# A change to a kernel

A Trainium2 kernel in Tile. Each change is traced through the code before it is run; then its result is given, and at the end why.

## The inputs

The reference program's inputs, by name, type and shape:

~~~text
x: float32 [1, 4096, 512]
ctx_1024: float32 [1, 3202, 512]
g_xattn: float32 [1]
g_ffn: float32 [1]
L0_xattn_w_sim: float32 [1536]
L0_xattn_b_sim: float32 [1]
L0_xattn_W_qv: float32 [2048, 512]
L0_xattn_b_qv: float32 [512]
L0_ffn_w_router: float32 [512, 8]
L0_ffn_b_router: float32 [8]
L0_ffn_w1: float32 [8, 512, 2048]
L0_ffn_b1: float32 [8, 2048]
L0_ffn_w2: float32 [8, 2048, 512]
L0_ffn_b2: float32 [8, 512]
~~~

## The kernel

This version passes the check below. Parts that the changes do not touch are left out, as marked.

~~~python
from contextlib import ExitStack
import concourse.bass as bass
from concourse import mybir, bass_isa
from concourse.masks import make_identity, make_upper_triangular
F32 = mybir.dt.float32
I32 = mybir.dt.int32
AF = mybir.ActivationFunctionType
ALU = mybir.AluOpType
AX = mybir.AxisListType
PSUM = bass.MemoryType.PSUM
DRAM = bass.MemoryType.DRAM
P = 128
EPS = 1e-5
EXP_FLOOR = -87.33654
def gated_layer(ctx, tc, x, x_t, ctxt, ctxt_t, ctxt_c, ctxt_r, g_xattn, g_ffn, w_sim, w_sim_r, b_sim, W_qv, W_qv_t, b_qv, b_qv_c, w_router, b_router, w1, b1, w2, b2, out):
    nc = tc.nc
    N, D = x.shape
    L = ctxt.shape[0]
    E, _, FF = w1.shape
    NT = N // P
    DC = D // P
    NF = FF // P
    CAP = max(1, int(1.25 * N / E))
    NST = CAP // P
    TG = 4 * P
    BW = D // 2 + E // 2
    B1 = D // 2 + E
    NG = N // TG
    assert NT * P == N and DC * P == D and NF * P == FF and NST * P == CAP and D == TG and L % 2 == 0 and NG * TG == N
    const = ctx.enter_context(tc.tile_pool(name="const", bufs=1))
    dram = ctx.enter_context(tc.tile_pool(name="dram", bufs=1, space=DRAM))
    ident = const.tile([P, P], F32, name="ident")
    make_identity(nc, ident)
    upper = const.tile([P, P], F32, name="upper")
    make_upper_triangular(nc, upper, val=1.0, diag=False)
    ones = const.tile([P, P], F32, name="ones")
    nc.vector.memset(ones, 1.0)
    neghalf = const.tile([P, 1], F32, name="neghalf")
    nc.gpsimd.memset(neghalf, -0.5)
    ws = const.tile([P, 3 * DC], F32, name="ws")
    nc.scalar.dma_start(ws, w_sim)
    NR = L % P
    wv = const.tile([P, 1 + NR, D], F32, name="wv")
    bsim = const.tile([P, 1], F32, name="bsim")
    nc.scalar.dma_start(bsim, b_sim.partition_broadcast(P))
    gx = const.tile([P, 1], F32, name="gx")
    nc.scalar.dma_start(gx, g_xattn.partition_broadcast(P))
    gf = const.tile([P, 1], F32, name="gf")
    nc.scalar.dma_start(gf, g_ffn.partition_broadcast(P))
    bqv = const.tile([P, D], F32, name="bqv")
# ... lines 51 to 53 left out
    qT_d = [dram.tile([P, DC, TG], F32, name=f"qT_d{g}", tag=f"qT_d{g}") for g in range(NG)]
    r_d = [dram.tile([P, 2, BW], F32, name=f"r_d{t}", tag=f"r_d{t}") for t in range(NT)]
    R = D + 4
    buf_d = dram.tile([E * CAP, R], F32, name="buf_d", tag="buf_d")
    hz = const.tile([P, NG, DC + 1], F32, name="hz")
    lmax = const.tile([P, NG], F32, name="lmax")
    hc = const.tile([P, DC], F32, name="hc")
    wrc = const.tile([P, DC, E], F32, name="wrc")
    nc.scalar.dma_start(wrc, w_router.rearrange("(c p) e -> p c e", p=P))
    we = const.tile([P, 4, DC, E], F32, name="we")
    sd = const.tile([P, NT], F32, name="sd")
    scales, normed = [], []
    def layernorm(sm, dst, src, t):
        st = sm.tile([P, 6], F32, name=f"st{t}", tag="st")
        with tc.issue_after(normed[-2]) if len(normed) > 1 else ExitStack():
            nc.vector.bn_stats(st, src)
        mv = sm.tile([P, 2], F32, name=f"mv{t}", tag="mv")
        nc.vector.bn_aggr(mv, st)
        rstd = sm.tile([P, 1], F32, name=f"rstd{t}", tag="rstd")
        ve = sm.tile([P, 1], F32, name=f"ve{t}", tag="ve")
# ... lines 74 to 80 left out
    def transposed(pool, src, name):
        ps = pool.tile([P, DC, P], F32, name=name, tag="tr")
        for c in range(DC):
            nc.tensor.transpose(ps[:, c, :], src[:, c * P : (c + 1) * P], ident)
        return ps
    NJ = L // (2 * P)
    LH = NJ * P
    LC = 2 * LH
    JH = NJ // 2
    PAIRS = [[j, j + 1] for j in range(0, NJ, 2)]
    assert NJ % 4 == 0 and LC + P + NR == L and 0 < NR <= 2
    with ExitStack() as s1:
        ee = s1.enter_context(tc.tile_pool(name="ee", bufs=1))
        kv = s1.enter_context(tc.tile_pool(name="kv", bufs=1))
        st = s1.enter_context(tc.tile_pool(name="st", bufs=5))
        sb = s1.enter_context(tc.tile_pool(name="sb1", bufs=1))
        sm = s1.enter_context(tc.tile_pool(name="sm1", bufs=2))
        ps_m = s1.enter_context(tc.tile_pool(name="ps_m1", bufs=6, space=PSUM))
        ps_tr = s1.enter_context(tc.tile_pool(name="ps_tr", bufs=2, space=PSUM))
        tt, ts, stt = nc.vector.tensor_tensor, nc.vector.tensor_scalar, nc.vector.scalar_tensor_tensor
        kt_d = [dram.tile([P, 7, 2, P], F32, name=f"kt_d{j}", tag=f"kt_d{j}") for j in range(NJ)]
        kc_d = dram.tile([P, 4, 2, P], F32, name="kc_d", tag="kc_d")
        KSLOT = {"1": 0, "2": 1, "7": 2, "4": 3, "5": 4, "6": 5, "3": 6}
        vs_d = [dram.tile([P, 4, JH, 256], F32, name=f"vs_d{i}", tag=f"vs_d{i}") for i in range(2)]
        vd_d = dram.tile([P, 256], F32, name="vd_d", tag="vd_d")
        wt_d = dram.tile([P, 8, DC, BW], F32, name="wt_d", tag="wt_d")
        bcol = kv.tile([P, DC], F32, name="bcol")
        nc.scalar.dma_start(bcol, b_qv_c)
        be = kv.tile([P, E], F32, name="be")
        E_t = []
        T_t = []
        def bank(name):
            return ps_m.tile([P, 2, 256], F32, name=name, tag="m")
        def diag_rows(dst, name, col):
            dg = sb.tile([P, 4, P], F32, name=f"dg{name}", tag="dg")
            tt(dg, ident.unsqueeze(1).to_broadcast([P, 4, P]), col.unsqueeze(2).to_broadcast([P, 4, P]), ALU.mult)
            return nc.tensor.matmul(dst, ones, dg.rearrange("p a b -> p (a b)"), start=True, stop=True)
        sw = kv.tile([P, 1 + NR], F32, name="sw")
        kr = kv.tile([P, NR], F32, name="kr")
        cr = kv.tile([P, DC, NR], F32, name="cr")
        nc.scalar.dma_start(cr, ctxt_r)
        live = {}
        queue = []
        mr_d = [dram.tile([2, 4, P], F32, name=f"mr_d{g}", tag=f"mr_d{g}") for g in range(NG)]
        eb_d = [dram.tile([1 + NR, 4, P], F32, name=f"eb_d{g}", tag=f"eb_d{g}") for g in range(NG)]
        def row_of(d):
            return d.flatten().partition_broadcast(P)
        def times_rows(q, dst, name):
            for k in range(1 + NR):
                junk = sb.tile([P, 4, P], F32, name=f"jq{name}_{k}", tag="dg").rearrange("p a b -> p (a b)")
                stt(junk, q, 1.0, wv[:, k, :], ALU.mult, ALU.mult, accum_out=dst[:, k : k + 1])
        def right_sums(g, qT, Qp):
            B11, B12, B21, B22 = (Qp[:, r : r + 2, c : c + 256] for r in (0, 2) for c in (0, 256))
            T1, T2, T4 = (sb.tile([P, 2, 256], F32, name=f"q{k}_{g}", tag=f"qt{k}") for k in (1, 2, 4))
            tt(T1, B12, B11, ALU.subtract)
            t2 = tt(T2, B22, T1, ALU.subtract)
            tt(B12, B22, B12, ALU.subtract)
            tt(T4, B21, T2, ALU.subtract)
            live[g] = {"qT": qT, "t2": t2, "B": {"1": B11, "6": T2, "7": B12, "5": T1, "2": B21, "4": T4, "3": B22}}
        def stage_a_first():
            qT = sb.tile([P, DC, TG], F32, name="qT0", tag="qT", bufs=2)
            Qp = sb.tile([P, DC, TG], F32, name="Qp0", tag="Qp")
            qs = []
            for t in range(4):
                q = sb.tile([P, D], F32, name=f"q{t}", tag="q" if t < 3 else "mb", bufs=3 if t < 3 else 1)
# ... lines 146 to 171 left out
        def left_rows(g, xw):
            tt(xw[:, :, 1:], xw[:, :, 1:], kr.unsqueeze(1).to_broadcast([P, 4, NR]), ALU.add)
            mr_ = sm.tile([P, 4], F32, name=f"mx{g}", tag="mxr")
            nc.vector.tensor_reduce(mr_, xw[:, :, 1:], AX.X, ALU.max)
            left[g] = xw, mr_
        def stage_a_rest(qs):
            w23 = sb.tile([P, 2, D], F32, name="w23", tag="vs", bufs=2)
            with tc.issue_after(queue[-1].ins):
                nc.sync.dma_start(w23.rearrange("p k d -> p (k d)"), w_sim_r[D:].partition_broadcast(P))
            for r in range(NR):
                junk = sb.tile([P, 4, P], F32, name=f"jk{r}", tag="dg").rearrange("p a b -> p (a b)")
# ... lines 183 to 185 left out
            xw = sm.tile([P, 4, 1 + NR], F32, name="xw0", tag="xw")
# ... lines 187 to 190 left out
            ps = ps_tr.tile([P, DC, P], F32, name="wrps", tag="tr")[:, 0, :E]
# ... lines 192 to 196 left out
            dg = sb.tile([P, 4, P], F32, name="dgb", tag="dg")
            for c in range(DC):
                ts(dg[:, c, :], ones, bcol[:, c : c + 1], None, ALU.mult)
            ps = ps_tr.tile([P, DC, P], F32, name="beps", tag="tr")[:, 0, :E]
# ... lines 201 to 203 left out
        def router_weights():
            parts = [[], [], [], []]
            a = sb.tile([P, DC, TG], F32, name="wq1", tag="hqT")
            parts[1].append((a, 0, D))
            a = sb.tile([P, 4, 2, BW], F32, name="wq2", tag="xr").rearrange("p a b c -> p (a b c)")[:, : DC * D]
            parts[2].append((a.rearrange("p (c f) -> p c f", c=DC), 0, D))
            for i, k in enumerate((2, 4)):
                parts[0].append((sb.tile([P, DC, 256], F32, name=f"wq0_{i}", tag=f"hs{k}"), i * 256, 256))
            for c in range(DC):
                t2 = ee.tile([P, 2, 256], F32, name=f"wq3_{c}", tag=f"T2{c}").rearrange("p a b -> p (a b)")
# ... lines 214 to 218 left out
            def products(ps, ks):
                for k in ks:
                    for a, f0, n in parts[k]:
                        for f in range(n // P):
                            for d in range(DC):
                                yield nc.tensor.matmul(
                                    ps[:, k, (f0 // P) + f, :], a[:, d, f * P : (f + 1) * P], wrc[:, d, :],
                                    start=k == ks[0] and f0 == 0 and f == 0 and d == 0, stop=d == DC - 1,
                                    skip_group_check=True,
                                )
            return products
        def behind(mm, products, n):
            for _ in range(n):
                with tc.issue_after(mm.ins):
                    mm = next(products, mm)
            return mm
        def stage_n(g):
            mv = sm.tile([P, 4, 2], F32, name=f"mv4_{g}", tag="mv4")
            xw = sm.tile([P, 4, 1 + NR], F32, name=f"xw{g}", tag="xw")
            mr = sm.tile([P, 2, 4], F32, name=f"mr{g}", tag="mr")
            mrb = sb.tile([P, 2, TG], F32, name=f"mrb{g}", tag="vc" if g > 1 else "hs1", bufs=2 if g > 1 else 1)
            for i in range(4):
                t = 4 * g + i
                q = sb.tile([P, D], F32, name=f"q{t}", tag="q", bufs=3)
                with tc.issue_after(queue[-1].ins):
                    nc.sync.dma_start(q, x[t * P : (t + 1) * P, :])
                st_ = sm.tile([P, 6], F32, name=f"st{t}", tag="st")
                nc.vector.bn_stats(st_, q)
                nc.vector.bn_aggr(mv[:, i, :], st_)
                times_rows(q, xw[:, i, :], t)
            ve = sm.tile([P, 4], F32, name=f"ve4_{g}", tag="ve4")
            nc.gpsimd.tensor_scalar(ve, mv[:, :, 1], EPS, None, ALU.add)
            nc.gpsimd.tensor_tensor(mr[:, 1, :], ve, neghalf.to_broadcast([P, 4]), ALU.pow)
            nc.gpsimd.tensor_copy(mr[:, 0, :], mv[:, :, 0])
            nc.gpsimd.dma_start(mr_d[g].rearrange("k i p -> p k i"), mr)
            nc.gpsimd.dma_start(mrb, row_of(mr_d[g]))
            nc.gpsimd.tensor_tensor(sd[:, 4 * g : 4 * g + 4], ve, mr[:, 1, :], ALU.mult)
            return mrb, mr, xw
        def stage_w(g, mr, xw):
            shape = [P, 4, 1 + NR]
            ms = sm.tile(shape, F32, name=f"ms{g}", tag="ms")
            tt(ms, mr[:, 0, :].unsqueeze(2).to_broadcast(shape), sw.unsqueeze(1).to_broadcast(shape), ALU.mult)
            tt(xw, xw, ms, ALU.subtract)
            tt(xw, xw, mr[:, 1, :].unsqueeze(2).to_broadcast(shape), ALU.mult)
            left_rows(g, xw)
        def load_queries(g):
            qT = sb.tile([P, DC, TG], F32, name=f"qT{g}", tag="qT", bufs=2)
            with tc.issue_after(queue[-1].ins):
                nc.sync.dma_start(qT, x_t[:, :, g * TG : (g + 1) * TG])
            return qT
        def stage_a(g, qT, mrb, last, exp):
            with tc.issue_after(last.ins):
                tt(qT, qT, mrb[:, 0, :].unsqueeze(1).to_broadcast([P, DC, TG]), ALU.subtract)
            tt(qT, qT, mrb[:, 1, :].unsqueeze(1).to_broadcast([P, DC, TG]), ALU.mult)
            Qp = sb.tile([P, DC, TG], F32, name=f"Qp{g}", tag="Qp")
            with tc.issue_after(exp.ins):
                for c in range(DC):
                    nc.scalar.activation(
                        Qp[:, c, :], qT[:, c, :], AF.Identity,
                        scale=ws[:, 2 * DC + c : 2 * DC + c + 1], bias=ws[:, DC + c : DC + c + 1],
                    )
                nc.scalar.dma_start(qT_d[g], qT)
            right_sums(g, qT, Qp)
        def build(j):
            kt = st.tile([P, 7, 2, P], F32, name=f"ktb{j}", tag="st")
            queue.append(nc.sync.dma_start(kt[:, 0:4].rearrange("p a b w -> p (a b) w"), ctxt_t[:, j, :, :]))
            A11, A12, A21, A22, S1, S2, S4 = (kt[:, k, :, :] for k in range(7))
            with tc.issue_after(live["norm"].ins if j < 2 else live[0]["t2"].ins):
                tt(S1, A21, A22, ALU.add)
                tt(S2, S1, A11, ALU.subtract)
            with tc.issue_after(live[0]["t2"].ins):
                tt(S4, A12, S2, ALU.subtract)
                tt(A21, A11, A21, ALU.subtract)
            return kt
        def build_rest():
            kc = st.tile([P, 4, 2, P], F32, name="kcb", tag="st")
            queue.append(nc.sync.dma_start(kc[:, 0:2].rearrange("p a b w -> p (a b) w"), ctxt_c))
            tt(kc[:, 2], kc[:, 0], kc[:, 1], ALU.add)
            nc.scalar.mul(kc[:, 3], kc[:, 0], -1.0)
            return kc
        def rows_of_pair(j):
            vc = st.tile([P, 2, D], F32, name=f"vc{j}", tag="st")
            with tc.issue_after(queue[-1].ins):
                if j < NJ:
                    rows = ctxt[:LC, :].rearrange("(h j p) d -> p h j d", h=2, p=P)[:, :, j, :]
                    queue.append(nc.sync.dma_start(vc, rows))
                else:
                    queue.append(nc.sync.dma_start(vc[:, 0, :], ctxt[LC : LC + P, :]))
            return vc
        def left_sums(name, vc, dst):
            vs = sb.tile([P, 4, 256], F32, name=f"vs{name}", tag="vs", bufs=2)
            A11, A21, A12, A22 = (vc[:, h, c : c + 256] for h in range(2) for c in (0, 256))
            tt(vs[:, 0, :], A21, A22, ALU.add)
            tt(vs[:, 1, :], vs[:, 0, :], A11, ALU.subtract)
            tt(vs[:, 2, :], A11, A21, ALU.subtract)
            total = tt(vs[:, 3, :], A12, vs[:, 1, :], ALU.subtract)
            nc.gpsimd.dma_start(dst, vs)
            return total
        def build_values(j, vc):
            return left_sums(f"v{j}", vc, vs_d[j // JH][:, :, j % JH, :])
        def build_rest_values(vc):
            vd = sb.tile([P, 256], F32, name="vd", tag="vs", bufs=2)
            tt(vd, vc[:, :256], vc[:, 256:], ALU.subtract)
            nc.gpsimd.dma_start(vd_d, vd)
        def build_weights(c):
            vc = sb.tile([P, 2, 2, BW], F32, name=f"wc{c}", tag="vc", bufs=2)
            for h in range(2):
                with tc.issue_after(queue[-1].ins):
                    nc.sync.dma_start(
                        vc[:, h, :, :256],
                        W_qv[(h + 1) * D + c * P : (h + 1) * D + (c + 1) * P, :].rearrange("p (j d) -> p j d", j=2),
                    )
            nc.vector.tensor_copy(vc[:, :, :, 256:], we[:, 1:3, c, :].rearrange("p h (j e) -> p h j e", j=2))
            nc.gpsimd.dma_start(wt_d[:, 0:4, c, :], vc.rearrange("p h j d -> p (h j) d"))
            B11, B12, B21, B22 = (vc[:, h, j, :] for h in range(2) for j in range(2))
            wt = sb.tile([P, 4, BW], F32, name=f"wt{c}", tag="vs", bufs=2)
            tt(wt[:, 0, :], B12, B11, ALU.subtract)
            tt(wt[:, 1, :], B22, wt[:, 0, :], ALU.subtract)
            tt(wt[:, 2, :], B22, B12, ALU.subtract)
            tt(wt[:, 3, :], B21, wt[:, 1, :], ALU.subtract)
            nc.gpsimd.dma_start(wt_d[:, 4:, c, :], wt)
        def load_keys(g, j):
            kt = st.tile([P, 7, 2, P], F32, name=f"kt{g}_{j}", tag="st")
            queue.append(nc.sync.dma_start(kt, kt_d[j]))
            return kt
        def load_rest(g):
            kc = st.tile([P, 4, 2, P], F32, name=f"kc{g}", tag="st")
            queue.append(nc.sync.dma_start(kc, kc_d))
            return kc
        def load_values(g, p, i, rest):
            vt = st.tile([P, JH + 1, 256], F32, name=f"vt{g}_{p}_{i}".replace(", ", "_"), tag="st")
# ... lines 350 to 360 left out
        def rest_of(c):
            return ctxt[LC : LC + P, c : c + 256]
        def chain(name, prod, done):
            def tmp(k):
                return sb.tile([P, 2, 256], F32, name=f"{k}{name}", tag=k)
# ... lines 366 to 388 left out
        def stage_s(g):
            B = live[g]["B"]
            M = sb.tile([P, 2, 2, 256], F32, name=f"M{g}", tag="M")
# ... lines 392 to 396 left out
            for jj, js in enumerate(PAIRS):
# ... lines 398 to 405 left out
                e = ee.tile([P, 2, 2, 2, 256], F32, name=f"E{g}_{jj}", tag=f"E{jj}")
                E_t.append(e)
                def prod(ps, p, start, stop):
                    for jl, j in enumerate(js):
                        for k in range(2):
                            nc.tensor.matmul(
                                ps[:, jl, :], kts[j][:, KSLOT[p], k, :], B[p][:, k, :],
                                start=start and jl == 0 and k == 0, stop=stop and k == 1, skip_group_check=True,
                            )
                e_add = chain(f"s{g}_{jj}", prod, lambda i, j: e[:, j, i, :, :])
                if g == 0:
                    for j in js:
                        nc.scalar.dma_start(kt_d[j], kts[j])
                if g == 0 and jj == 2:
                    with tc.issue_after(e_add.ins):
                        stage_a_rest(first_qs)
                if g == 0 and jj == 3:
                    live[g]["we"] = router_weights()
                if g == 1:
                    with tc.issue_after(e_add.ins):
                        if live["then"]:
                            live["then"].pop(0)()
                        if 0 < jj <= DC:
                            build_weights(jj - 1)
                if jj == 4 and 0 < g < NG - 1:
                    ahead[g + 1] = stage_n(g + 1)
                if jj == 0:
                    tt(M, e[:, :, 0], e[:, :, 1], ALU.max)
                else:
# ... lines 435 to 437 left out
            for i, terms in enumerate((((0, "1"), (1, "2")), ((2, "3"), (3, "7")))):
                for a, p in terms:
                    for k in range(2):
                        mm = nc.tensor.matmul(
                            ps[:, i, :], kc[:, a, k, :], B[p][:, k, :],
                            start=i == 0 and a == 0 and k == 0, stop=a % 2 == 1 and k == 1, skip_group_check=True,
# ... lines 444 to 446 left out
            ec = ee.tile([P, 2, 256], F32, name=f"Ec{g}", tag="Ec")
# ... lines 448 to 450 left out
            tt(M[:, :, 0, :], M[:, :, 0, :], ec, ALU.max)
            beside = iter(())
            if g == 0:
                pw = bank("we").rearrange("p a b -> p (a b)")[:, : 4 * DC * E]
                pw = pw.rearrange("p (k c e) -> p k c e", k=4, c=DC)
                beside = live[g]["we"](pw, [1, 2, 0, 3])
                live[g]["pw"] = pw
            mm = behind(mm, beside, 12)
            ps = ps_tr.tile([P, 4, P], F32, name=f"mps{g}", tag="tr")
            for i in range(4):
                with tc.issue_after(mm.ins):
                    mm = nc.tensor.transpose(ps[:, i, :], M[:, i // 2, 0, (i % 2) * P : (i % 2 + 1) * P], ident)
            mm = behind(mm, beside, 12)
            mt = sm.tile([P, 4], F32, name=f"mt{g}", tag="mt")
            nc.vector.tensor_reduce(mt, ps, AX.X, ALU.max)
            tt(mt, mt, left[g][1], ALU.max)
            ps = ps_tr.tile([P, 4, P], F32, name=f"mbps{g}", tag="tr").rearrange("p a b -> p (a b)")
            with tc.issue_after(mm.ins):
                mm = diag_rows(ps, f"m{g}", mt)
            live[g]["beside"], live[g]["mm"] = beside, behind(mm, beside, 24)
            m = sm.tile([P, 4], F32, name=f"m{g}", tag="mm")
            xw = left.pop(g)[0]
            live[g]["xw"] = xw
            stt(m, xw[:, :, 0], bsim, mt, ALU.add, ALU.add)
            tt(xw[:, :, 1:], xw[:, :, 1:], mt.unsqueeze(2).to_broadcast([P, 4, NR]), ALU.subtract)
            m1 = sm.tile([P, 1], F32, name=f"m1{g}", tag="m1")
            nc.vector.tensor_reduce(m1, m, AX.X, ALU.max)
            nc.gpsimd.partition_all_reduce(lmax[:, g : g + 1], m1, P, bass_isa.ReduceOp.max)
            nl = sm.tile([P, 1], F32, name=f"nl{g}", tag="nl")
            nc.gpsimd.tensor_scalar(nl, lmax[:, g : g + 1], -1.0, None, ALU.mult)
            live[g]["m"], live[g]["nl"] = m, nl
            mb = sb.tile([P, 2, 256], F32, name=f"mb{g}", tag="mb")
            nc.scalar.copy(mb.rearrange("p a b -> p (a b)"), ps)
            live[g]["mt"], live[g]["mb"] = mt, mb
        def stage_e(g, first):
# ... lines 486 to 490 left out
            def powers(e, m):
                live[g]["last"] = tt(e, e, m, ALU.subtract)
                live[g]["exp"] = nc.scalar.activation(e, e, AF.Exp)
                done.append(live[g]["exp"])
                if len(done) == 5:
                    with tc.issue_after(done[-1].ins):
                        pooled(g)
            def sums(lr, jj, SM):
                if jj:
                    tt(SM, E_t[0][:, lr] if jj == 1 else SM, E_t[jj][:, lr], ALU.add)
            def close(lr, SM):
                tt(SM[:, 0], SM[:, 0], SM[:, 1], ALU.add)
                tt(mb[:, lr, :], SM[:, 0, 0, :], SM[:, 0, 1, :], ALU.add)
                tt(mb[:, lr, :], mb[:, lr, :], ec[:, lr, :], ALU.add)
# ... lines 505 to 509 left out
            for lr in range(2):
                SM = sb.tile([P, 2, 2, 256], F32, name=f"SM{g}_{lr}", tag="M")
                for jj in range(n_jj + 1):
# ... lines 513 to 519 left out
                    if jj:
                        sums(lr, jj - 1, SM)
                        if lr and not first:
                            if jj == 1:
                                continue
                            for k in ([0, 1] if jj == 2 else [jj - 1]):
                                e = E_t[k]
                                t2 = ee.tile([P, 2, 256], F32, name=f"T2{g}_{k}", tag=f"T2{k}")
# ... lines 528 to 531 left out
        def stage_v(g, early, between):
            E, T = list(E_t), list(T_t)
            hqT = sb.tile([P, DC, TG], F32, name=f"hqT{g}", tag="hqT")
# ... lines 535 to 537 left out
            def product(ps, what, right, start=True, stop=True, rest=None, right_c=None):
                for i in range(2):
                    vt = load_values(g, what, i, rest)
                    js = list(range(i * JH, (i + 1) * JH)) + ([NJ] if i and rest is not None else [])
                    for j in js:
                        for b in range(2):
                            nc.tensor.matmul(
                                ps[b], vt[:, j - i * JH, b * P : (b + 1) * P], right(j) if j < NJ else right_c,
                                start=start and j == 0 and b == 0, stop=stop and i == 1 and j == js[-1],
                                skip_group_check=True,
                            )
            if g == 0:
                beside, mm = v["beside"], v["mm"]
                ps = [bank(f"vv{b}") for b in range(DC)]
                for j in range(NJ + 1):
                    vc = rows_of_pair(j)
                    for h in range(2 if j < NJ else 1):
                        for b in range(DC):
                            with tc.issue_after(mm.ins):
                                mm = nc.tensor.matmul(
                                    ps[b], vc[:, h, b * P : (b + 1) * P], E[j // 2][:, :, h, j % 2, :] if j < NJ else ec,
                                    start=j == 0 and h == 0, stop=j == NJ, skip_group_check=True,
                                )
                            mm = behind(mm, beside, 1)
                    with tc.issue_after(v["last"].ins):
                        if j < NJ:
                            total = build_values(j, vc)
                        else:
                            build_rest_values(vc[:, 0, :])
                    if j == 2:
                        with tc.issue_after(v["last"].ins):
                            nc.vector.tensor_copy(we, v["pw"])
                    if j == 3:
                        with tc.issue_after(v["last"].ins):
                            ahead[1] = stage_n(1)
                    if j == 5:
                        early()
                    if j == 8:
                        v["sums"] = total
                assert next(beside, 0) == 0
# ... lines 578 to 580 left out
            else:
                def right(lr, h):
                    return lambda j: E[j // 2][:, lr, h, j % 2, :]
                def right_t(j):
                    return T[j // 2][:, j % 2, :]
                def one(name):
                    ps = bank(f"{name}v{g}")
                    return ps, [ps[:, b, :] for b in range(2)]
                def tmp(k):
                    return sb.tile([P, 2, 256], F32, name=f"{k}v{g}", tag=k)
                def out(i, j):
                    return hqT[:, 2 * i : 2 * i + 2, j * 256 : (j + 1) * 256]
# ... lines 593 to 623 left out
            def rest_rows():
                for c in (2, 3, 0, 1):
                    for r in range(NR):
                        stt(hqT[:, c, :], v["prb"][r], cr[:, c, r : r + 1], hqT[:, c, :], ALU.mult, ALU.add)
                mb = v["mb"]
                ps = ps_tr.tile([P, 4, P], F32, name=f"rsps{g}", tag="tr")
                for i in range(4):
                    nc.tensor.matmul(
                        ps[:, 0, i : i + 1], mb[:, i // 2, (i % 2) * P : (i % 2 + 1) * P], ones[:, 0:1], start=True, stop=True
                    )
                ri = sm.tile([P, 4], F32, name=f"ri{g}", tag="ri")
                tt(ri, ps[:, 0, :4], v["eb"][:, 1, :], ALU.add)
                for r in range(1, NR):
                    tt(ri, ri, v["eb"][:, 1 + r, :], ALU.add)
                nc.vector.reciprocal(ri, ri)
                ts(ri, ri, tgx, None, ALU.mult)
                v["ri"] = ri
                for c in range(DC):
                    tt(v["qT"][:, c, :], v["qT"][:, c, :], hqT[:, c, :], ALU.mult)
            def left_operand():
                A11, A21 = (hqT[:, :, c : c + 256] for c in (0, 256))
                A12, A22 = (v["qT"][:, :, c : c + 256] for c in (0, 256))
                S1, S2, S4 = (sb.tile([P, DC, 256], F32, name=f"hs{k}_{g}", tag=f"hs{k}") for k in (1, 2, 4))
                tt(S1, A21, A22, ALU.add)
                tt(S2, S1, A11, ALU.subtract)
                tt(S4, A12, S2, ALU.subtract)
                tt(A21, A11, A21, ALU.subtract)
                v["A"] = {"1": A11, "6": S2, "7": A21, "5": S1, "2": A12, "4": A22, "3": S4}
                xr = sb.tile([P, 4, 2, BW], F32, name=f"xr{g}", tag="xr")
                for i in range(4):
                    t = 4 * g + i
                    with tc.issue_after(queue[-1].ins):
                        nc.sync.dma_start(xr[:, i, :, :256], x[t * P : (t + 1) * P, :].rearrange("p (j d) -> p j d", j=2))
                    with tc.issue_after(v["last"].ins):
                        tt(xr[:, i, :, :256], xr[:, i, :, :256], bqv.rearrange("p (j d) -> p j d", j=2), ALU.add)
                with tc.issue_after(v["last"].ins):
                    nc.vector.tensor_copy(
                        xr[:, :, :, 256:],
                        be.rearrange("p (j e) -> p j e", j=2).unsqueeze(1).to_broadcast([P, 4, 2, BW - 256]),
                    )
                v["x"] = xr
# ... lines 665 to 667 left out
            else:
                live["then"] = [rest_rows, left_operand]
        def pooled(g):
            eb = sm.tile([P, 1 + NR, 4], F32, name=f"eb{g}", tag="eb")
            nc.scalar.activation(eb[:, 0, :], live[g]["m"], AF.Exp, bias=live[g]["nl"])
            nc.scalar.activation(eb[:, 1:, :], live[g]["xw"][:, :, 1:].rearrange("p i r -> p r i"), AF.Exp)
            nc.gpsimd.dma_start(eb_d[g].rearrange("r i p -> p (r i)"), eb.rearrange("p r i -> p (r i)"))
            ebb = sb.tile([P, TG], F32, name=f"ebb{g}", tag="ebb")
            nc.gpsimd.dma_start(ebb, row_of(eb_d[g][0]))
            if g == 0:
                prb = [
                    ee.tile([P, 2, 256], F32, name=f"prb{g}_{r}", tag=f"T2{4 + r}").rearrange("p a b -> p (a b)")
                    for r in range(NR)
                ]
                for r in range(NR):
                    nc.gpsimd.dma_start(prb[r], row_of(eb_d[g][1 + r]))
            else:
                prb = sb.tile([P, NR, TG], F32, name=f"prb{g}", tag="vs", bufs=2)
                nc.gpsimd.dma_start(prb.rearrange("p r t -> p (r t)"), row_of(eb_d[g][1:]))
                prb = [prb[:, r, :] for r in range(NR)]
            live[g]["prb"] = prb
            live[g]["ebb"], live[g]["eb"] = ebb, eb
        def stage_z(g):
            v = live[g]
            ebb = v["ebb"]
            with tc.issue_after(v["exp"].ins):
                nc.scalar.activation(ebb, ebb, AF.Copy, accum_out=hz[:, g, DC : DC + 1])
            for c in range(DC):
                junk = sb.tile([P, 4, P], F32, name=f"jz{g}_{c}", tag="dg").rearrange("p a b -> p (a b)")
                stt(junk, v["qT"][:, c, :], 1.0, ebb, ALU.mult, ALU.mult, accum_out=hz[:, g, c : c + 1])
        def stage_d(g):
            v = live.pop(g)
            A, xs, ri = v["A"], v["x"], v["ri"]
            slot = {"1": 0, "2": 2, "3": 3, "5": 4, "6": 5, "7": 6, "4": 7}
            def banks(name):
                return [bank(f"{name}d{g}_{m}").rearrange("p a b -> p (a b)")[:, :BW] for m in range(2)]
            def prod(ps, p, start=True, stop=True):
                wt = st.tile([P, DC, BW], F32, name=f"wp{g}_{p}", tag="st")
                nc.sync.dma_start(wt, wt_d[:, slot[p], :, :])
                for m in range(2):
                    for k in range(DC):
                        nc.tensor.matmul(
                            ps[m], A[p][:, k, m * P : (m + 1) * P], wt[:, k, :],
                            start=start and k == 0, stop=stop and k == DC - 1, skip_group_check=True,
                        )
            def tmp(k):
                return sb.tile([P, 2, BW], F32, name=f"{k}d{g}", tag=k)
            def out(c, i, j):
                for m in range(2):
                    r = xs[:, 2 * i + m, j, :]
                    stt(r, c[m], ri[:, 2 * i + m : 2 * i + m + 1], r, ALU.mult, ALU.add)
            def total(dst, ps, u):
                for m in range(2):
                    tt(dst[:, m, :], ps[m], u[:, m, :], ALU.add)
                return dst
            def out_sum(ps, u, i, j):
                c = total(tmp("p1"), ps, u)
                out([c[:, m, :] for m in range(2)], i, j)
# ... lines 726 to 748 left out
        RH = R // 2
        zero = kv.tile([P, RH + 2], F32, name="zero")
# ... lines 751 to 761 left out
            def early():
                if g + 1 < NG:
                    live["qT"] = load_queries(g + 1)
            def between():
                if g + 1 < NG:
                    with tc.issue_after(live[g]["last"].ins):
                        stage_w(g + 1, *ahead[g + 1][1:])
                    stage_a(g + 1, live.pop("qT"), ahead[g + 1][0], live[g].get("sums", live[g]["last"]), live[g]["exp"])
                with tc.issue_after(live[g]["last"].ins):
                    stage_z(g)
                if g:
                    for _ in range(-(-E * NST // (NG - 1))):
                        if blocks:
                            i = blocks.pop()
                            with tc.issue_after(queue[-1].ins):
                                for h in range(2):
                                    nc.sync.dma_start(
                                        buf_d[i * P : (i + 1) * P, h * RH : (h + 1) * RH], zero[:, 2 * h : 2 * h + RH]
                                    )
            stage_v(g, early, between)
        stage_d(NG - 1)
        gm = sm.tile([P, 1], F32, name="gm", tag="m1")
        nc.vector.tensor_reduce(gm, lmax, AX.X, ALU.max, negate=True)
        fac = sm.tile([P, NG], F32, name="fac", tag="fac", bufs=1)
# ... lines 786 to 788 left out
        hsum = sm.tile([P, DC + 1], F32, name="hsum", tag="hsum", bufs=1)
        nc.vector.tensor_reduce(hsum, hs.rearrange("p t k -> p k t"), AX.X, ALU.add)
        zi = sm.tile([P, 1], F32, name="zi", tag="zi", bufs=1)
        nc.vector.reciprocal(zi, hsum[:, DC : DC + 1])
        ts(hc, hsum[:, :DC], zi, None, ALU.mult)
    wpool = ctx.enter_context(tc.tile_pool(name="wpool", bufs=1, side="right", reuse_waits="tile"))
    weights = {}
    FH = FF // 2
    KH = FH // P
    KQ = KH // 2
    def load_half(e, h):
        w1_t = wpool.tile([P, DC, FH], F32, name=f"w1_{e}_{h}", tag="w1", bufs=2)
        nc.sync.dma_start(w1_t, w1[e, :, h * FH : (h + 1) * FH].rearrange("(c p) f -> p c f", p=P))
        w2_t = wpool.tile([P, KH, D], F32, name=f"w2_{e}_{h}", tag="w2", bufs=2)
        nc.sync.dma_start(w2_t, w2[e, h * FH : (h + 1) * FH, :].rearrange("(c p) d -> p c d", p=P))
        weights[e, h] = (w1_t, w2_t)
    G = 4
    with ExitStack() as s2:
        c2 = s2.enter_context(tc.tile_pool(name="c2", bufs=1, reuse_waits="tile"))
        sb = s2.enter_context(tc.tile_pool(name="sb2", bufs=3, reuse_waits="tile"))
        sm = s2.enter_context(tc.tile_pool(name="sm2", bufs=4, reuse_waits="tile"))
        ps_mm = s2.enter_context(tc.tile_pool(name="ps_mm", bufs=3, space=PSUM, reuse_waits="tile"))
        ps_po = s2.enter_context(tc.tile_pool(name="ps_po", bufs=1, space=PSUM, reuse_waits="tile"))
        W1 = c2.tile([P, DC, 2, B1], F32, name="W1")
        W4 = c2.tile([P, DC, D], F32, name="W4")
# ... lines 814 to 827 left out
        br = c2.tile([P, E], F32, name="br")
        nc.sync.dma_start(br, b_router.partition_broadcast(P))
        rev_i = c2.tile([P, E], I32, name="rev_i")
        nc.gpsimd.iota(rev_i, pattern=[[-1, E]], base=E, channel_multiplier=0)
        rev = c2.tile([P, E], F32, name="rev")
        nc.vector.tensor_copy(rev, rev_i)
        past_i = c2.tile([P, 1], I32, name="past_i")
        nc.gpsimd.iota(past_i, pattern=[[0, 1]], base=2 * E * CAP, channel_multiplier=1)
        past = c2.tile([P, 1], F32, name="past")
        nc.vector.tensor_copy(past, past_i)
        tok_i = c2.tile([P, NT], I32, name="tok_i")
        nc.gpsimd.iota(tok_i, pattern=[[P, NT]], base=0, channel_multiplier=1)
        tok = c2.tile([P, NT], F32, name="tok")
        nc.vector.tensor_copy(tok, tok_i)
        first_i = c2.tile([P, E], I32, name="first_i")
        nc.gpsimd.iota(first_i, pattern=[[NST, E]], base=0, channel_multiplier=0)
        scatters = []
        STEPS = [list(range(t, t + G)) for t in range(0, NT - 2 * G, G)]
        STEPS += [list(range(t, t + G // 2)) for t in range(NT - 2 * G, NT, G // 2)]
        qTs = {}
        tt, ts, red = nc.vector.tensor_tensor, nc.vector.tensor_scalar, nc.vector.tensor_reduce
# ... lines 849 to 851 left out
        def small(name, shape, dt=F32):
            return sm.tile(shape, dt, name=name, tag=name.rstrip("0123456789"), bufs=3)
        def begin(g):
            s = Step()
            s.g, s.tiles, s.n = g, STEPS[g], len(STEPS[g])
            s.sum, s.ssd, s.lg = small(f"sum{g}", [P, s.n]), small(f"ssd{g}", [P, s.n]), small(f"lg{g}", [P, s.n, E])
            s.x1 = []
            s.base = small(f"base{g}", [P, s.n, E])
            return s
        def tile_mm(s, i):
            t = s.tiles[i]
            g, q = divmod(t, 4)
            if g not in qTs:
                qTs[g] = sb.tile([P, DC, TG], F32, name=f"q2T{g}", tag="q2T")
# ... lines 866 to 869 left out
            r = sb.tile([P, 2, BW], F32, name=f"r2_{t}", tag="r2", bufs=6)
            nc.sync.dma_start(r, r_d[t])
            ps = ps_mm.tile([P, 2, 512], F32, name=f"x1p{t}", tag="mm")
# ... lines 873 to 877 left out
            x1 = sb.tile([P, D], F32, name=f"x1_{t}", tag="x1", bufs=G + 2)
# ... lines 879 to 882 left out
            junk = sb.tile([P, D], F32, name=f"jx{t}", tag="jx", bufs=2)
# ... lines 884 to 896 left out
        def scale(s):
            g, n = s.g, s.n
            s.rstd = small(f"rstd{g}", [P, n])
            nc.gpsimd.tensor_scalar(s.rstd, s.ssd, float(D) ** -3, EPS, ALU.mult, ALU.add)
            return nc.gpsimd.tensor_tensor(s.rstd, s.rstd, neghalf.to_broadcast([P, n]), ALU.pow)
        def choose(s):
            g, n = s.g, s.n
            def T(name, shape):
                return small(f"{name}{g}", shape)
            def wide(a):
                return a.unsqueeze(2).to_broadcast([P, n, E])
# ... lines 908 to 912 left out
            s.xn = sb.tile([P, n, R], F32, name=f"xn{g}", tag="xn", bufs=5)
# ... lines 914 to 953 left out
        def place(s):
            g, n = s.g, s.n
            def T(name, shape, dt=F32):
                return small(f"{name}{g}", shape, dt)
            ps = ps_po.tile([P, G, E], F32, name=f"pos{g}", tag="pos")[:, :n, :]
# ... lines 959 to 998 left out
        def send(n):
            for _ in range(min(n, len(routed))):
                dispatch(*routed.pop(0))
        def place_prev():
            if prev is not None:
                place(prev)
                routed.extend((prev, i) for i in range(prev.n))
# ... lines 1006 to 1027 left out
    with ExitStack() as s3:
        sb = s3.enter_context(tc.tile_pool(name="sb3", bufs=2, reuse_waits="tile"))
        cb = s3.enter_context(tc.tile_pool(name="cb3", bufs=1, reuse_waits="tile"))
        ps_m = s3.enter_context(tc.tile_pool(name="ps_m", bufs=6, space=PSUM, reuse_waits="tile"))
        ps_tr = s3.enter_context(tc.tile_pool(name="ps_tr3", bufs=2, space=PSUM, reuse_waits="tile"))
        b1_t = cb.tile([P, E * NF], F32, name="b1_t", tag="b1")
        nc.sync.dma_start(b1_t, b1)
        HC = CAP // 2
        MH = 2 * P
        DH = D // 2
        tt = nc.vector.tensor_tensor
        sno_i = cb.tile([P, E * NST], I32, name="sno_i", tag="sno_i")
        nc.gpsimd.iota(sno_i, pattern=[[P, E * NST]], base=0, channel_multiplier=1)
        sno = cb.tile([P, E * NST], F32, name="sno", tag="sno")
        nc.vector.tensor_copy(sno, sno_i)
        accs = []
        for i in range(NST):
            a = cb.tile([P, D], F32, name=f"acc{i}", tag=f"acc{i}")
            nc.gpsimd.memset(a, 0.0)
            accs.append(a)
        def bank(name):
            return ps_m.tile([P, 512], F32, name=name, tag="m")
        def left_sums(S1, S2, S4, A11, A12, A21, A22):
            tt(S1, A21, A22, ALU.add)
            tt(S2, S1, A11, ALU.subtract)
            tt(S4, A12, S2, ALU.subtract)
            return tt(A21, A11, A21, ALU.subtract)
        def seven(tag, n, A11, A12, A22, S1, S2, S3, S4, B11, B21, B22, T1, T2, T3, T4, done):
            def prod(ps, A, B, start=True, stop=True):
                for i, (a, b) in enumerate(zip(A, B)):
                    nc.tensor.matmul(
                        ps, a, b, start=start and i == 0, stop=stop and i == len(A) - 1, skip_group_check=True
                    )
            pa = bank(f"pa{tag}")[:, :n]
            prod(pa, A11, B11, stop=False)
            p1 = sb.tile([P, HC], F32, name=f"p1{tag}", tag="p1")[:, :n]
# ... lines 1064 to 1066 left out
            u2 = sb.tile([P, HC], F32, name=f"u2{tag}", tag="u2")[:, :n]
# ... lines 1068 to 1070 left out
            u3 = sb.tile([P, HC], F32, name=f"u3{tag}", tag="u3")[:, :n]
# ... lines 1072 to 1083 left out
        def expert_in(e, after=None):
            xT = cb.tile([P, DC, CAP], F32, name=f"bT{e}", tag="bT")
            cf = sb.tile([P, NST], F32, name=f"cf{e}", tag="cf", bufs=E)
            ti = sb.tile([P, NST], I32, name=f"ti{e}", tag="ti", bufs=E)
            for s in range(NST):
                xb = sb.tile([P, R], F32, name=f"xb{e}_{s}", tag="xb", bufs=NST)
                ld = nc.sync.dma_start(xb, buf_d[e * CAP + s * P : e * CAP + (s + 1) * P, :])
                row_loads.append(ld.ins)
                if e == 0:
                    for i in scatters:
                        tc.add_manual_dep(
# ... lines 1095 to 1100 left out
                dc = sb.tile([P, 1], F32, name=f"dc{e}_{s}", tag="dc")
# ... lines 1102 to 1108 left out
            T1, T2, T4 = (cb.tile([P, 2, HC], F32, name=f"x{k}_{e}", tag=f"x{k}") for k in (1, 2, 4))
# ... lines 1110 to 1114 left out
        def rows_of(ti, s):
            return bass.IndirectOffsetOnAxis(ap=ti[:, s : s + 1], axis=0)
        def w1_sums(e, h):
            W = weights[e, h][0]
            A11, A12, A21, A22 = (W[:, c : c + 2, f * P * KQ : (f + 1) * P * KQ] for f in (0, 1) for c in (0, 2))
            S1, S2, S4 = (cb.tile([P, 2, P * KQ], F32, name=f"w1s{k}_{e}_{h}", tag=f"w1s{k}") for k in (1, 2, 4))
            last_sum[0] = left_sums(S1, S2, S4, A11, A12, A21, A22)
            return A11, A12, A22, S1, S2, A21, S4
        def w2_sums(e, h):
            W = weights[e, h][1]
            B11, B12, B21, B22 = (W[:, k : k + KQ, d : d + DH] for k in (0, KQ) for d in (0, DH))
            T1, T2, T3, T4 = (cb.tile([P, KQ, DH], F32, name=f"w2t{k}_{e}_{h}", tag=f"w2t{k}") for k in (1, 2, 3, 4))
            tt(T1, B12, B11, ALU.subtract)
            tt(T2, B22, T1, ALU.subtract)
            tt(T3, B22, B12, ALU.subtract)
            tt(T4, B21, T2, ALU.subtract)
            return tuple([b[:, k, :] for k in range(KQ)] for b in (B11, B21, B22, T1, T2, T3, T4))
# ... lines 1132 to 1137 left out
        for e in range(E):
            b2_t = sb.tile([P, D], F32, name=f"b2_{e}", tag="b2")
            nc.sync.dma_start(b2_t, b2[e].partition_broadcast(P))
            xs, cf, ti = nxt
            for s in range(NST):
# ... lines 1143 to 1146 left out
                for i in stored:
                    tc.add_manual_dep(
# ... lines 1149 to 1152 left out
            outs = [cb.tile([P, D], F32, name=f"o{e}_{s}", tag=f"o{s}") for s in range(NST)]
            for h in range(2):
                W2 = weights.pop((e, h))[1] if (e, h) != (0, 0) else weights[0, 0][1]
                weights[e, h] = (None, W2)
                hT = cb.tile([P, KH, CAP], F32, name=f"h{e}_{h}", tag="h")
                hS = [cb.tile([P, KQ, MH], F32, name=f"hs{k}_{e}_{h}", tag=f"hs{k}") for k in (1, 2, 4)]
                for f in range(KQ):
# ... lines 1160 to 1162 left out
                    def hidden(block, ps, u):
                        if block == "22":
                            tt(hi[:, HC:], ps, u, ALU.add)
                        elif block == "11":
                            nc.scalar.activation(lo[:, :HC], ps, AF.Gelu, bias=b_lo)
                        elif block == "21":
                            tt(hi[:, :HC], ps, u, ALU.add)
                            nc.scalar.activation(hi, hi, AF.Gelu, bias=b_hi)
                        else:
                            tt(lo[:, HC:], ps, u, ALU.add)
                            nc.scalar.activation(lo[:, HC:], lo[:, HC:], AF.Gelu, bias=b_lo)
                    A = [[a[:, k, f * P : (f + 1) * P] for k in range(2)] for a in w1s]
# ... lines 1175 to 1188 left out
                if ahead + 1 < 2 * E:
                    load_half(*divmod(ahead + 1, 2))
                def keep(dst, ps, u):
                    if h == 0 and u is None:
                        nc.scalar.copy(dst, ps)
                    elif h == 0:
                        tt(dst, ps, u, ALU.add)
                    else:
                        if u is not None:
                            tt(dst, dst, u, ALU.add)
                        tt(dst, ps, dst, ALU.add)
# ... lines 1200 to 1203 left out
                for m in range(2):
# ... lines 1205 to 1207 left out
                    A = [
# ... lines 1209 to 1213 left out
                    def result(block, ps, u):
                        i, j = int(block[0]) - 1, int(block[1]) - 1
                        keep(outs[2 * i + m][:, j * DH : (j + 1) * DH], ps, u)
# ... lines 1217 to 1229 left out
_PRE = ("L0_xattn_", "L0_ffn_")
def kernel(**inputs):
# ... lines 1232 to 1276 left out
    for name, v in arrays.items():
        feeds[f"in_{name}"] = np.ascontiguousarray(v)
        aps[name] = nc.dram_tensor(f"in_{name}", v.shape, mybir.dt.from_np(v.dtype), kind="ExternalInput").ap()
    aps["out"] = nc.dram_tensor("out", shape[1:], F32, kind="ExternalOutput").ap()
# ... lines 1281 to 1285 left out
~~~

## The check

Each version is built for the chip and then run in the instruction-level simulator with its race detector on. The run must end, and the outputs must be finite and agree with the reference within bounds. A version can fail by a data race, a semaphore race, a deadlock, NaN or inf, wrong values, a read of memory that it has not written, or a refusal by the build. The simulator fills memory that was never written with NaN and refuses most reads of bytes that still belong to an earlier tile. Tile gives a tile its slot at its first write; tiles of one tag take their slots in the order in which the code first writes them, while other ready work may be reordered; a deadlock over slots is found when the kernel is built. The race detector takes semaphore waits and drains, with what follows from them, as order. Queue order serves between TensorE's matmuls and transposes, except in the row-tile case below; on another engine it does not order a compute instruction's write after an earlier compute instruction's read, whatever the distance. It also counts as data races, when nothing orders them, two engines on one PSUM bank and 32-partition quadrant, reads included; two matmuls from different row tiles of one tiling mode into one bank and quadrant; and two Pool instructions in which different Q7 cores both read or both write the same 16 partitions, the cores being counted from each operand's start partition. A wait on an engine's compute instruction covers its earlier compute instructions. Most reads of SBUF or PSUM bytes last written under another tensor's name are refused, padding included.

## Change 1, to the kernel above

~~~diff
--- before.py
+++ after.py
@@ -312,14 +312,14 @@
             tt(vs[:, 1, :], vs[:, 0, :], A11, ALU.subtract)
             tt(vs[:, 2, :], A11, A21, ALU.subtract)
             total = tt(vs[:, 3, :], A12, vs[:, 1, :], ALU.subtract)
-            nc.gpsimd.dma_start(dst, vs)
+            nc.scalar.dma_start(dst, vs)
             return total
         def build_values(j, vc):
             return left_sums(f"v{j}", vc, vs_d[j // JH][:, :, j % JH, :])
         def build_rest_values(vc):
             vd = sb.tile([P, 256], F32, name="vd", tag="vs", bufs=2)
             tt(vd, vc[:, :256], vc[:, 256:], ALU.subtract)
-            nc.gpsimd.dma_start(vd_d, vd)
+            nc.scalar.dma_start(vd_d, vd)
         def build_weights(c):
             vc = sb.tile([P, 2, 2, BW], F32, name=f"wc{c}", tag="vc", bufs=2)
             for h in range(2):
@@ -425,8 +425,8 @@
                     with tc.issue_after(e_add.ins):
                         if live["then"]:
                             live["then"].pop(0)()
-                        if 0 < jj <= DC:
-                            build_weights(jj - 1)
+                        if 0 < jj <= DC - 2:
+                            build_weights(jj + 1)
                 if jj == 4 and 0 < g < NG - 1:
                     ahead[g + 1] = stage_n(g + 1)
                 if jj == 0:
@@ -455,19 +455,19 @@
                 pw = pw.rearrange("p (k c e) -> p k c e", k=4, c=DC)
                 beside = live[g]["we"](pw, [1, 2, 0, 3])
                 live[g]["pw"] = pw
-            mm = behind(mm, beside, 12)
+            mm = behind(mm, beside, 6)
             ps = ps_tr.tile([P, 4, P], F32, name=f"mps{g}", tag="tr")
             for i in range(4):
                 with tc.issue_after(mm.ins):
                     mm = nc.tensor.transpose(ps[:, i, :], M[:, i // 2, 0, (i % 2) * P : (i % 2 + 1) * P], ident)
-            mm = behind(mm, beside, 12)
+            mm = behind(mm, beside, 7)
             mt = sm.tile([P, 4], F32, name=f"mt{g}", tag="mt")
             nc.vector.tensor_reduce(mt, ps, AX.X, ALU.max)
             tt(mt, mt, left[g][1], ALU.max)
             ps = ps_tr.tile([P, 4, P], F32, name=f"mbps{g}", tag="tr").rearrange("p a b -> p (a b)")
             with tc.issue_after(mm.ins):
                 mm = diag_rows(ps, f"m{g}", mt)
-            live[g]["beside"], live[g]["mm"] = beside, behind(mm, beside, 24)
+            live[g]["beside"], live[g]["mm"] = beside, behind(mm, beside, 8)
             m = sm.tile([P, 4], F32, name=f"m{g}", tag="mm")
             xw = left.pop(g)[0]
             live[g]["xw"] = xw
@@ -546,6 +546,20 @@
                                 start=start and j == 0 and b == 0, stop=stop and i == 1 and j == js[-1],
                                 skip_group_check=True,
                             )
+            def rows_and_bias():
+                xr = sb.tile([P, 4, 2, BW], F32, name=f"xr{g}", tag="xr")
+                for i in range(4):
+                    t = 4 * g + i
+                    with tc.issue_after(queue[-1].ins):
+                        nc.sync.dma_start(xr[:, i, :, :256], x[t * P : (t + 1) * P, :].rearrange("p (j d) -> p j d", j=2))
+                    with tc.issue_after(v["last"].ins):
+                        tt(xr[:, i, :, :256], xr[:, i, :, :256], bqv.rearrange("p (j d) -> p j d", j=2), ALU.add)
+                with tc.issue_after(v["last"].ins):
+                    nc.vector.tensor_copy(
+                        xr[:, :, :, 256:],
+                        be.rearrange("p (j e) -> p j e", j=2).unsqueeze(1).to_broadcast([P, 4, 2, BW - 256]),
+                    )
+                v["x"] = xr
             if g == 0:
                 beside, mm = v["beside"], v["mm"]
                 ps = [bank(f"vv{b}") for b in range(DC)]
@@ -572,6 +586,11 @@
                             ahead[1] = stage_n(1)
                     if j == 5:
                         early()
+                    if j == 6:
+                        rows_and_bias()
+                    if j in (7, 9):
+                        with tc.issue_after(v["last"].ins):
+                            build_weights((j - 7) // 2)
                     if j == 8:
                         v["sums"] = total
                 assert next(beside, 0) == 0
@@ -649,22 +668,10 @@
                 tt(S4, A12, S2, ALU.subtract)
                 tt(A21, A11, A21, ALU.subtract)
                 v["A"] = {"1": A11, "6": S2, "7": A21, "5": S1, "2": A12, "4": A22, "3": S4}
-                xr = sb.tile([P, 4, 2, BW], F32, name=f"xr{g}", tag="xr")
-                for i in range(4):
-                    t = 4 * g + i
-                    with tc.issue_after(queue[-1].ins):
-                        nc.sync.dma_start(xr[:, i, :, :256], x[t * P : (t + 1) * P, :].rearrange("p (j d) -> p j d", j=2))
-                    with tc.issue_after(v["last"].ins):
-                        tt(xr[:, i, :, :256], xr[:, i, :, :256], bqv.rearrange("p (j d) -> p j d", j=2), ALU.add)
-                with tc.issue_after(v["last"].ins):
-                    nc.vector.tensor_copy(
-                        xr[:, :, :, 256:],
-                        be.rearrange("p (j e) -> p j e", j=2).unsqueeze(1).to_broadcast([P, 4, 2, BW - 256]),
-                    )
-                v["x"] = xr
             if g:
                 rest_rows()
                 left_operand()
+                rows_and_bias()
             else:
                 live["then"] = [rest_rows, left_operand]
         def pooled(g):
~~~

### Trace

**1. The hunks.**
- `left_sums` and `build_rest_values`: stores of `vs` (tag `vs`, two slots) and `vd` move from the GpSimd queue to the ACT queue. Destinations `vs_d` and `vd_d` are unchanged.
- `stage_s`, g == 1: the condition becomes `0 < jj <= DC - 2`, with `build_weights(jj + 1)`.
- `stage_s`, `behind` counts: 12, 12, 24 become 6, 7, 8. These touch the iterator `beside` and the PSUM bank `pw` (tag `m`).
- `stage_v`: new `rows_and_bias` (tile `xr{g}`, tag `xr`), called at j == 6 for g == 0 and after `left_operand` otherwise.
- `stage_v`, g == 0: `build_weights((j - 7) // 2)` at j in (7, 9).
- `left_operand` loses the same block.

**2. Stores on the ACT queue.** An fp32 to fp32 plain copy is legal there; the Trainium skill's DMA page ties casting and accumulating transfers to GpSimd, not plain ones. `vs` is written by four `tt` calls before `nc.scalar.dma_start(dst, vs)`, and Tile makes the DMA wait on them. The later tile of tag `vs` takes the slot only after the release, which depends on the DMA. DRAM reads of `vs_d` are tracked through the dram tile. Nothing in the printed lines turns on which queue issues the store.

**3. Weight indices.** With D == TG == 512, DC = 4. At g == 1, jj = 1 and 2 give `build_weights(2)` and `build_weights(3)`. In `stage_v(0)`, j = 7 gives 0 and j = 9 gives 1. All four values of c are covered once, before `stage_d`, whose call sites are partly left out. For j = 9 to occur, NJ must be at least 9; the old `jj - 1` had to reach c = 3 at jj = 4, so PAIRS had at least five entries, and NJ % 4 == 0 makes NJ at least 12. Index coverage holds.

**4. What `build_weights` reads.** It copies `we[:, 1:3, c, :]`. Formerly that happened in `stage_s(1)`; now it first happens at j == 7 of `stage_v(0)`. The writer is `nc.vector.tensor_copy(we, v["pw"])` at j == 2, so `we` has a writer under its own name earlier in program order. The question passes to what `pw` holds at j == 2.

**5. How many products the iterator yields.** `products` loops over k in [1, 2, 0, 3], the parts of k, `n // P` values of f, and DC values of d.
- k = 1: one part of 512 columns, 4 × 4 = 16 matmuls.
- k = 2: the same, 16.
- k = 0: two parts of 256 columns, 2 × 2 × 4 = 16.
- k = 3: the appending lines are left out; the four `wq3_{c}` tiles hold 512 floats per partition each, as much as another 512-column part, which would give 16.

The first three quarters alone are certain: 48 matmuls. Quarter 3 starts only after them.

**6. How many are drawn before the copy.** The printed `stage_s` calls now draw 6 + 7 + 8 = 21, where they drew 48. In `stage_v(0)`, for each j < NJ, the loops over h (2) and b (4) each execute `mm = behind(mm, beside, 1)`: 8 per j.
- After j = 0: 21 + 8 = 29.
- After j = 1: 37.
- After j = 2: 45.

The statement `if j == 2:` follows these loops in the same trip, so exactly 45 matmuls precede `nc.vector.tensor_copy(we, v["pw"])`. Before the change the count would have been 48 + 24 = 72, enough for all 64.

**7. What lies in the bank at the copy.** 45 = 16 (k = 1) + 16 (k = 2) + 13 (k = 0). Within k = 0, the thirteenth product is f0 = 256, f = 1, d = 0, so `pw[:, 0, 3, :]` holds one of four contraction terms. For k = 3 no matmul has been issued: `pw[:, 3, :, :]` is unwritten. The copy covers `we = [P, 4, DC, E]`, all four quarters, so it reads those columns.

**8. Could the scheduler repair the order?** Dependencies come from tile accesses in traced order. The copy is traced before the remaining products, which therefore come after it as writes following a read of the same bank. Their values never reach `we`. `assert next(beside, 0) == 0` does not help: 19 products remain after j = 2; j = 3 and 4 take 16 and j = 5 takes 3, so the iterator is exhausted and the assert holds. The build is silent.

**9. Could unseen code draw the rest?** `stage_e` is partly left out and runs between; its printed lines do not touch `live[g]["beside"]`. `stage_v` takes `v["beside"], v["mm"]` as `stage_s` stored them. No printed line draws 19 more, and the missing lines are not guessed at.

**10. What the read meets.** `pw` comes from `bank("we")`, tag `m` with six slots. By the end of `stage_s(0)`, that tag's banks have gone round through the chains' products, so the columns of quarter 3 hold bytes written under an earlier tile's name, or NaN if never written. The first matmul's `start` clears only the has_written bits over the bank, not the data, as the Trainium skill's PSUM page states. The simulator refuses this read.

**11. `rows_and_bias` at j == 6.** Tag `xr` with one slot held `wq2`, read by products 17 to 32; these are issued by j = 1, so the slot can be released before the new DMA. `bqv` is a const tile and `be` belongs to `kv`, declared early; its filling in `stage_a_rest` is left out but is called in `stage_s(0)` at jj == 2. The later user `stage_d` reads `v["x"]`, set earlier than before. No fault appears here.

**12. Slots held longer.** `wq0_*` (tags `hs2`, `hs4`) and `wq3_*` (T20 to T23) stay until their last products, now at j = 5. `left_operand` for g = 0 runs later, through `live["then"]`. `stage_n(1)` at j == 3 places `mrb1` on `hs1`, which no router part uses. PSUM tag `m` needs `pw` plus four `vv` banks: five of six. No cycle over slots is visible.

**13. Weighing.** The premature copy at j == 2 is fixed by program order, hence met on every schedule, and it comes before any use of `we` or any output. Partly summed quarter 0 would give wrong values, but the refused read of quarter 3 occurs in the same instruction. The forecast is a read of unwritten or stale PSUM bytes; the remaining doubt is the left-out part of `stage_e`.

Verdict before the run: it reads memory that it has not written, or goes out of bounds (chance of passing: 7 in 100).

### Result

The version read memory that it had not written, or went out of bounds.

~~~text
RuntimeError: Attempt to read data for psum tensor we_740 (id: 38) accessed memory that's potentially conflicting with
  - p6s0_5_686 (line 113, 
~~~

## Trying a fix

Steps 6, 7 and 10 found this fault. The refused tensor `we_740` is the bank behind `pw`, read by the copy into `we`; `p6s0_5_686` is the earlier tile there. The message is cut after its line 113. The copy has to follow product 64, hence trip j == 5.

~~~diff
--- before.py
+++ after.py
@@ -579,11 +579,10 @@
                         else:
                             build_rest_values(vc[:, 0, :])
-                    if j == 2:
-                        with tc.issue_after(v["last"].ins):
-                            nc.vector.tensor_copy(we, v["pw"])
                     if j == 3:
                         with tc.issue_after(v["last"].ins):
                             ahead[1] = stage_n(1)
                     if j == 5:
+                        with tc.issue_after(v["last"].ins):
+                            nc.vector.tensor_copy(we, v["pw"])
                         early()
                     if j == 6:
~~~

The draws are 21 + 8 × 6 = 69 by the end of trip 5, so all 64 products precede the copy, while the first `build_weights` reads `we` only at j == 7. The bank of `pw` is held until trip 5, beside four `vv` banks of six, and no new bank is asked for meanwhile. The remaining risk is a second fault in the moved rows or weights, or a left-out reader of `we`; a pass is likely. Chance of passing: 82 in 100.

The patched version passed the check.

The pass confirms that every product is now issued before the copy into `we`; the patched version was not run on a chip. The patch cures the fault. It gives up nothing of the change. By the printed lines `j == 6` would also serve, since `build_weights` first reads `we` at `j == 7`; it was not run. The total of 64 rests partly on left-out lines, and no run tested the moved rows and weights alone.

## Why change 1 failed

A copy out of PSUM takes only what matmuls traced before it have written; most reads of bytes last written under another tensor's name are refused, which is the check's rule. Before the change, 48 + 24 = 72 draws stood ahead of the copy at `j == 2`, more than all the products.

The fault would also be there on a chip: by the code, later products never reach `we`, so its quarter 3 would be stale and part of its quarter 0 partly summed; no chip run shows it. The printed reader, `build_weights`, takes only `we[:, 1:3, c, :]`, quarters that were complete at the copy, so harm to an output rests on left-out readers of quarters 0 and 3.

The trace in hindsight. The forecast was right, by the right cause. Steps 5 to 7 and 10 decided it. The count of 16 for k = 3 rested partly on left-out lines, but 48 certain products already exceed 45. Step 13's remark that the partly summed quarter 0 would give wrong values is not supported by the printed lines, since no printed reader takes that quarter. Step 8's remainder of 19, spent by j = 5, recounts correctly. Step 9's doubt about unseen draws is settled by the refusal. The patched version keeps the moved rows and slots of steps 11 and 12 and passes. One detail of step 12 is false: products 33 to 48 read the `wq0_*` tiles, and the 48th is drawn at j = 3, so of these two groups only `wq3_3`, the last of the `wq3_*` tiles, is held until j = 5; its conclusion about slots does not change.

To carry over. When a change lowers how many items are drawn from a generator of interleaved matmuls, count the draws made before each read of their PSUM bank; an exhaustion check placed after that read does not protect it.
